# A change to a kernel

A Trainium2 kernel in Tile for eight cores. Each change is traced through the code before it is run; then its result is given, and at the end why.

## The inputs

From the reference program:

~~~python
kernel_name = 'mk_cond_resid_d2_seqx_r2_dbef81'
~~~

The reference program's inputs, by name, type and shape, before any split over the cores:

~~~text
x: bfloat16 [8, 512, 1024]
cond_2048: bfloat16 [8, 1024]
L0_cond_Wq: bfloat16 [16, 512, 32]
L0_cond_Wk: bfloat16 [16, 512, 32]
L0_cond_Wv: bfloat16 [16, 512, 32]
L0_cond_Wo: bfloat16 [512, 512]
L1_cond_coupling: bfloat16 [1024, 1024]
L1_cond_bias: bfloat16 [1024]
~~~

## The kernel

This version passes the check below. Lines that stand in the diff are not repeated here, as marked.

~~~python
import numpy as np
import concourse.bass as bass
from concourse import mybir
from concourse.masks import make_identity
F32 = mybir.dt.float32
F16 = mybir.dt.float16
BF = mybir.dt.bfloat16
ALU = mybir.AluOpType
ACTF = mybir.ActivationFunctionType
AX = mybir.AxisListType
P = 128
H = 0.01
# ... lines 13 to 23 stand in the diff
def p_coeffs():
    def step(q, k1, k2, k3, p):
        l1 = EPS * (q - BE * p)
        l2 = EPS * (q + H / 2 * k1 - BE * (p + H / 2 * l1))
        l3 = EPS * (q + H / 2 * k2 - BE * (p + H / 2 * l2))
        l4 = EPS * (q + H * k3 - BE * (p + H * l3))
        return p + H / 6 * (l1 + 2 * l2 + 2 * l3 + l4)
    eye = np.eye(5)
    return [step(*eye[i]) for i in range(5)]
def kernel(tc, ins, outs):
    nc = tc.nc
# ... lines 35 to 331 stand in the diff
~~~

## The check

Each version is built for the chip and then run in the instruction-level simulator with its race detector on. The run must end, and the outputs must be finite and agree with the reference within bounds. A version can fail by a data race, a semaphore race, a deadlock, NaN or inf, wrong values, a read of memory that it has not written, or a refusal by the build. The simulator fills memory that was never written with NaN and refuses most reads of bytes that still belong to an earlier tile. Tile gives a tile its slot at its first write; tiles of one tag take their slots in the order in which the code first writes them, while other ready work may be reordered; a deadlock over slots is found when the kernel is built. The race detector takes semaphore waits and drains, with what follows from them, as order. Queue order serves between TensorE's matmuls and transposes, except in the row-tile case below; on another engine it does not order a compute instruction's write after an earlier compute instruction's read, whatever the distance. It also counts as data races, when nothing orders them, two engines on one PSUM bank and 32-partition quadrant, reads included; two matmuls from different row tiles of one tiling mode into one bank and quadrant; and two Pool instructions in which different Q7 cores both read or both write the same 16 partitions, the cores being counted from each operand's start partition. A wait on an engine's compute instruction covers its earlier compute instructions. Most reads of SBUF or PSUM bytes last written under another tensor's name are refused, padding included.

## Change 1, to the kernel above

~~~diff
--- before.py
+++ after.py
@@ -13,11 +13,11 @@
 EPS = 0.08
 AL = 0.7
 BE = 0.8
-SG = 600.0
+NB = 8
+WC = 32
+WF = 64
 T_STEPS = 512
-NB = 8
-W = 32
-NW = T_STEPS // W
+NF = T_STEPS // WF
 def input_shard_spec():
     ax = ("core_a", "core_b", "hbm")
     return {"x": (ax, None, None), "cond_2048": (ax, None)}
@@ -35,297 +35,458 @@
     x, cond, out = ins["x"], ins["cond_2048"], outs[0]
     wq, wk, wv, wo = (ins["L0_cond_W" + c] for c in "qkvo")
     coup, bias = ins["L1_cond_coupling"], ins["L1_cond_bias"]
-    ca, cb1, cb2, cb3, rho = p_coeffs()
+    CA, _, _, _, RHO = p_coeffs()
+    SP = (1 + RHO) * (CA / 2) / 100.0
     V, A, G, PE, SY = nc.vector, nc.scalar, nc.gpsimd, nc.tensor, nc.sync
+    def mm(o, l, r, start=False, stop=False):
+        PE.matmul(o, l, r, start=start, stop=stop, skip_group_check=True)
+    def flat(t):
+        return t.rearrange("p b w -> p (b w)")
     with tc.sbuf_pool(name="const", bufs=1) as cp:
+        xs = cp.tile([P, 4, 1024], BF, name="xs")
+        wqkv = cp.tile([P, 3, 4, 32], BF, name="wqkv")
+        wos = cp.tile([P, 4, 512], BF, name="wos")
+        mrow = cp.tile([64, 1024], BF, name="mrow")
+        mb = cp.tile([P, NB], BF, name="mb")
+        bb = cp.tile([P, NB], BF, name="bb")
+        ct = cp.tile([P, NB, 1024], BF, name="ct")
+        for e in range(4):
+            (SY if e % 2 else A).dma_start(xs[:, e, :], x[0, e * P : (e + 1) * P, :])
+        for j, w_ in enumerate((wq, wk, wv)):
+            (G if j == 0 else SY if j == 1 else A).dma_start(wqkv[:, j, :, :], w_[1].rearrange("(e p) d -> p e d", p=P))
+        G.dma_start(mrow[0:33, :], cond[0:1, :].to_broadcast([33, 1024]))
+        SY.dma_start(wos[:], wo[:, :].rearrange("(b p) t -> p b t", p=P))
+        with nc.allow_non_contiguous_dma("small column loads"):
+            A.dma_start(mb[:], cond[0, :].rearrange("(b p) -> p b", p=P))
+            G.dma_start(bb[:], bias[:].rearrange("(b p) -> p b", p=P))
+        for b in range(NB):
+            SY.dma_start_transpose(out=ct[:, :, b * P : (b + 1) * P], in_=coup[b * P : (b + 1) * P, :])
         i32 = cp.tile([P, P], F32, name="i32")
         make_identity(nc, i32[:])
-        def ident(name, scale, dt):
+        def ident(name, scale, dt, eng=None):
             t = cp.tile([P, P], dt, name=name)
-            V.tensor_scalar(t[:], i32[:], float(scale), None, ALU.mult)
+            (eng or G).tensor_scalar(t[:], i32[:], float(scale), None, ALU.mult)
             return t
-        i16 = ident("i16", 1.0, F16)
-        ib = ident("ib", 1.0, BF)
-        ct = cp.tile([P, NB, 1024], BF, name="ct")
+        ib = ident("ib", 1.0, BF, V)
+        i16 = ident("i16", 1.0, F16, V)
+        sel = cp.tile([P, 32], F32, name="sel")
+        V.tensor_tensor(sel[:], i32[:, 0:32], i32[:, 32:64], ALU.add)
+        V.tensor_tensor(sel[:], sel[:], i32[:, 64:96], ALU.add)
+        selb = cp.tile([P, 32], BF, name="selb")
+        V.tensor_tensor(selb[:], sel[:], i32[:, 96:128], ALU.add)
+        kap = H * EPS * BE
+        GAM = H * 512 / 6
+        im = ident("im", -1.0, F16)
+        ip2 = ident("ip2", -kap / 2, F16)
+        ip4 = ident("ip4", -kap, F16)
+        iw1 = ident("iw1", 2.0**-9, F16)
+        iw2 = ident("iw2", 2.0**-8, F16)
+        hbias = cp.tile([P, 1], F32, name="hbias")
+        G.memset(hbias[:], H)
         x1 = cp.tile([P, NB, T_STEPS], F32, name="x1")
         uu = cp.tile([P, NB, T_STEPS], F32, name="uu")
-        mcol = cp.tile([P, NB], F32, name="mcol")
-        bcol = cp.tile([P, NB], F32, name="bcol")
-        with tc.sbuf_pool(name="att", bufs=1) as ap, tc.sbuf_pool(name="attw", bufs=2) as aw:
-            xs = ap.tile([P, 4, 1024], BF, name="xs")
-            for e in range(4):
-                (SY if e % 2 else A).dma_start(xs[:, e, :], x[0, e * P : (e + 1) * P, :])
-            wqkv = ap.tile([P, 3, 4, 32], BF, name="wqkv")
-            for j, w_ in enumerate((wq, wk, wv)):
-                SY.dma_start(wqkv[:, j, :, :], w_[1].rearrange("(e p) d -> p e d", p=P))
-            wos = ap.tile([P, 4, 512], BF, name="wos")
-            A.dma_start(wos[:], wo[:, :].rearrange("(b p) t -> p b t", p=P))
-            mrow = ap.tile([1, 1024], BF, name="mrow")
-            SY.dma_start(mrow[:], cond[0:1, :])
-            mb = ap.tile([P, NB], BF, name="mb")
-            bb = ap.tile([P, NB], BF, name="bb")
-            with nc.allow_non_contiguous_dma("small column loads"):
-                SY.dma_start(mb[:], cond[0, :].rearrange("(b p) -> p b", p=P))
-                SY.dma_start(bb[:], bias[:].rearrange("(b p) -> p b", p=P))
-            cn = ap.tile([P, NB, 1024], BF, name="cn")
-            for b in range(NB):
-                (SY if b % 2 else A).dma_start(cn[:, b, :], coup[b * P : (b + 1) * P, :])
-            V.tensor_copy(mcol[:], mb[:])
-            V.tensor_scalar(bcol[:], bb[:], -AL / BE, None, ALU.add)
-            brow = ap.tile([1, 1024], BF, name="brow")
-            V.tensor_scalar(brow[:], mrow[:], 1e30, -1e30, ALU.mult, ALU.add)
-            ones = ap.tile([1, P], BF, name="ones")
-            V.memset(ones[:], 1.0)
-            with tc.psum_pool(name="aps", bufs=2) as pp:
-                qT = ap.tile([32, 1024], F16, name="qT")
-                kT = ap.tile([32, 1024], F16, name="kT")
-                for j, (dst, sc) in enumerate(((qT, 1.0 / np.sqrt(32.0)), (kT, 1.0))):
-                    ps = pp.tile([P, 1024], F32, name="big")
-                    for hf in range(2):
-                        for e in range(4):
-                            PE.matmul(ps[0:32, hf * 512 : hf * 512 + 512], wqkv[:, j, e, :], xs[:, e, hf * 512 : hf * 512 + 512], start=(e == 0), stop=(e == 3))
-                    A.activation(dst[:], ps[0:32, :], ACTF.Copy, scale=float(sc))
-                vs = ap.tile([P, NB, 32], F16, name="vs")
-                psv = pp.tile([P, NB, 32], F32, name="hd", bufs=1)
-                for s in range(NB):
-                    for e in range(4):
-                        PE.matmul(psv[:, s, :], xs[:, e, s * P : (s + 1) * P], wqkv[:, 2, e, :], start=(s == 0 and e == 0), stop=(s == NB - 1 and e == 3), skip_group_check=True)
-                A.activation(vs[:], psv[:], ACTF.Copy)
-                psw = pp.tile([P, 1024], F32, name="big")
-                for j in range(16):
-                    b, r = divmod(j, 4)
-                    PE.matmul(psw[0:32, 0:512], ib[:, r * 32 : r * 32 + 32], wos[:, b, :], start=(j == 0), stop=(j == 15))
-                ws = ap.tile([32, 512], F16, name="ws")
-                A.activation(ws[:], psw[0:32, 0:512], ACTF.Copy)
-                hT = ap.tile([32, 1024], F16, name="hT")
-                for qb in range(NB):
-                    ps = pp.tile([P, 1024], F32, name="big")
-                    for hf in range(2):
-                        sl = slice(hf * 512, hf * 512 + 512)
-                        PE.matmul(ps[:, sl], qT[:, qb * P : (qb + 1) * P], kT[:, sl], start=True, stop=False)
-                        PE.matmul(ps[:, sl], ones[:], brow[:, sl], start=False, stop=True)
-                    nm = aw.tile([P, 1], F32, name="nm")
-                    V.tensor_reduce(nm[:], ps[:], axis=AX.X, op=ALU.max, negate=True)
-                    pr = aw.tile([P, 1024], F16, name="pr")
-                    rs = aw.tile([P, 1], F32, name="rs")
-                    A.activation(pr[:], ps[:], ACTF.Exp, bias=nm[:], accum_out=rs[:])
-                    pt = pp.tile([P, NB, P], F16, name="pt", bufs=2)
-                    for kb in range(NB):
-                        PE.transpose(pt[:, kb, :], pr[:, kb * P : (kb + 1) * P], i16[:])
-                    pts = aw.tile([P, NB, P], F16, name="pts")
-                    V.tensor_copy(pts[:], pt[:])
-                    ph = pp.tile([P, NB, 32], F32, name="hd", bufs=1)
-                    for kb in range(NB):
-                        PE.matmul(ph[:, 0, :], pts[:, kb, :], vs[:, kb, :], start=(kb == 0), stop=(kb == NB - 1))
-                    rr = aw.tile([P, 1], F32, name="rr")
-                    V.reciprocal(rr[:], rs[:])
-                    V.tensor_tensor(rr[:], rr[:], mcol[:, qb : qb + 1], ALU.mult)
-                    hn = aw.tile([P, 32], F16, name="hn")
-                    V.tensor_scalar(hn[:], ph[:, 0, :], rr[:], None, ALU.mult)
-                    pht = pp.tile([P, P], F16, name="pht", bufs=1)
-                    PE.transpose(pht[0:32, :], hn[:], i16[:])
-                    V.tensor_copy(hT[:, qb * P : (qb + 1) * P], pht[0:32, :])
-                    po = pp.tile([P, 1024], F32, name="big")
-                    for e in range(4):
-                        PE.matmul(po[:, e * P : (e + 1) * P], xs[:, e, qb * P : (qb + 1) * P], ib[:], start=(e == 0), stop=False, skip_group_check=True)
-                    PE.matmul(po[:, 0:512], hT[:, qb * P : (qb + 1) * P], ws[:], start=False, stop=True, skip_group_check=True)
-                    V.tensor_copy(x1[:, qb, :], po[:, 0:512])
-                    A.activation(uu[:, qb, :], po[:, 0:512], ACTF.Identity, bias=bcol[:, qb : qb + 1])
-                for kb in range(NB):
-                    pc = pp.tile([P, NB, P], BF, name="pt", bufs=2)
-                    for b in range(NB):
-                        PE.transpose(pc[:, b, :], cn[:, b, kb * P : (kb + 1) * P], ib[:])
-                    (V.tensor_copy if kb % 2 else A.copy)(ct[:, kb, :], pc[:].rearrange("p a b -> p (a b)"))
-        i32a = ident("i32a", ca / SG, F32)
-        i32s = ident("i32s", 1.0 / 6.0, F32)
-        ib2 = ident("ib2", 2.0, F16)
-        ib3 = ident("ib3", 3.0, F16)
-        ibm = ident("ibm", -1.0, F16)
-        ibm6 = ident("ibm6", -6.0, F16)
-        dq = ident("dq", -H * EPS / 2 / SG, BF)
-        dq2 = ident("dq2", -H * EPS / SG, BF)
-        dp = ident("dp", H * EPS / 2 * BE, BF)
-        dp2 = ident("dp2", H * EPS * BE, BF)
-        dk1 = ident("dk1", -H * EPS * H / 4, BF)
-        dk2 = ident("dk2", -H * EPS * H / 2, BF)
-        db = [ident(f"db{i}", c, BF) for i, c in enumerate((cb1, cb2, cb3, cb1 + cb2 + cb3))]
-        with tc.sbuf_pool(name="st", bufs=1) as sp, tc.sbuf_pool(name="tmp", bufs=2) as tp, \
-                tc.sbuf_pool(name="kk", bufs=2) as kp, tc.psum_pool(name="ps", bufs=1) as pp, \
-                tc.sbuf_pool(name="ob", bufs=1) as op:
-            W1 = W + 1
-            NA = 3
-            atiles = []
-            for i in range(NA):
-                t = sp.tile([P, NB, W1], F32, name=f"a{i}")
-                V.memset(t[:], 0.0)
-                atiles.append(t)
-            rt = sp.tile([P, NB, W1], F32, name="rt")
-            V.memset(rt[:], float(rho))
-            V.memset(rt[:, :, 0:1], 0.0)
-            acnt = [0]
-            def new_a():
-                t = atiles[acnt[0] % NA]
-                acnt[0] += 1
+        mcol = cp.tile([P, NB, 1], F32, name="mcol")
+        bcol = cp.tile([P, NB, 1], F32, name="bcol")
+        V.tensor_copy(mcol[:, :, 0], mb[:])
+        V.tensor_scalar(bcol[:, :, 0], bb[:], -AL / BE, None, ALU.add)
+        hT = cp.tile([32, 1024], F16, name="hT")
+        ws = cp.tile([32, 512], F16, name="ws")
+        with tc.sbuf_pool(name="att", bufs=1) as ap, tc.sbuf_pool(name="attw", bufs=3) as aw, tc.psum_pool(name="aps", bufs=2) as pp:
+            qa = ap.tile([64, 1024], F16, name="qa")
+            qb_ = ap.tile([66, 1024], F16, name="qb")
+            ka = ap.tile([66, 1024], F16, name="ka")
+            G.memset(qa[32:64, :], 0.0)
+            G.memset(qa[32:33, :], 32768.0)
+            G.memset(qb_[32:64, :], 0.0)
+            G.memset(qb_[32:33, :], 32768.0)
+            G.memset(ka[32:64, :], 0.0)
+            G.memset(ka[64:66, :], 1.0)
+            G.memset(ka[64:65, :], 32768.0)
+            anyf = ap.tile([64, 1], F32, name="anyf")
+            V.tensor_reduce(anyf[32:33, :], mrow[32:33, :], axis=AX.X, op=ALU.max)
+            V.tensor_scalar(ka[32:33, :], mrow[32:33, :], anyf[32:33, :], 60000.0, ALU.subtract, ALU.mult)
+            vs = ap.tile([P, NB, 64], F16, name="vs")
+            G.memset(vs[:, :, 32:64], 1.0)
+            isq = float(1.0 / np.sqrt(32.0))
+            pw = pp.tile([P, 512], F32, name="mid")
+            ps = pp.tile([P, 1024], F32, name="big")
+            for hf in range(2):
+                for e in range(4):
+                    mm(ps[0:64, hf * 512 : hf * 512 + 512], wqkv[:, 0:2, e, :].rearrange("p j d -> p j d"), xs[:, e, hf * 512 : hf * 512 + 512], start=(e == 0), stop=(e == 3))
+            for hf in range(2):
+                sl = slice(hf * 512, hf * 512 + 512)
+                A.activation(ka[0:32, sl], ps[32:64, sl], ACTF.Copy)
+                V.tensor_scalar(qa[0:32, sl], ps[0:32, sl], isq, None, ALU.mult)
+            for b in range(4):
+                mm(pw[0:32, :], selb[:], wos[:, b, :], start=(b == 0), stop=(b == 3))
+            A.activation(ws[:], pw[0:32, :], ACTF.Copy)
+            pv = pp.tile([P, 512], F32, name="mid")
+            pvv = pv[:, 0:256].rearrange("p (s d) -> p s d", d=32)
+            for s in range(NB):
+                for e in range(4):
+                    mm(pvv[:, s, :], xs[:, e, s * P : (s + 1) * P], wqkv[:, 2, e, :], start=(s == 0 and e == 0), stop=(s == NB - 1 and e == 3))
+            A.activation(vs[:, :, 0:32], pvv, ACTF.Copy)
+            G.tensor_copy(qb_[0:32, :], qa[0:32, :])
+            nm = ap.tile([P, NB], F32, name="nm")
+            nmh = ap.tile([P, NB, 2], F16, name="nmh")
+            def smax(qb):
+                ps = pp.tile([P, 1024], F32, name="big")
+                for hf in range(2):
+                    sl = slice(hf * 512, hf * 512 + 512)
+                    mm(ps[:, sl], qa[:, qb * P : (qb + 1) * P], ka[0:64, sl], start=True, stop=True)
+                V.tensor_reduce(nm[:, qb : qb + 1], ps[:], axis=AX.X, op=ALU.max, negate=True)
+            def mrows(hf):
+                s4 = slice(hf * 4, hf * 4 + 4)
+                V.tensor_scalar(nmh[:, s4, 0], nm[:, s4], 1.0 / 32768, None, ALU.mult)
+                V.scalar_tensor_tensor(nmh[:, s4, 1], nmh[:, s4, 0], -32768.0, nm[:, s4], ALU.mult, ALU.add)
+                pr = pp.tile([P, 512], F32, name="row", bufs=1)
+                for j in range(4):
+                    mm(pr[0:2, j * P : (j + 1) * P], nmh[:, hf * 4 + j, :], i16[:], start=(j == 0), stop=(j == 3))
+                A.activation(qb_[64:66, hf * 512 : hf * 512 + 512], pr[0:2, :], ACTF.Copy)
+            hts = {}
+            def st(hf, kb):
+                pst = pp.tile([P, 512], F32, name="mid")
+                mm(pst[:], ka[:, kb * P : (kb + 1) * P], qb_[:, hf * 512 : hf * 512 + 512], start=True, stop=True)
+                pT = aw.tile([P, 512], F16, name="pT")
+                A.activation(pT[:], pst[:], ACTF.Exp)
+                return pT
+            def hv(hf, kb, pT):
+                if kb == 0:
+                    hts[hf] = pp.tile([64, 512], F32, name="ht", bufs=1)
+                mm(hts[hf][:], vs[:, kb, :], pT[:], start=(kb == 0), stop=(kb == NB - 1))
+                if kb == NB - 1:
+                    sl = slice(hf * 512, hf * 512 + 512)
+                    rc = aw.tile([32, 512], F32, name="rc")
+                    V.reciprocal(rc[:], hts[hf][32:64, :])
+                    V.tensor_tensor(rc[:], rc[:], mrow[0:32, sl], ALU.mult)
+                    V.tensor_tensor(hT[:, sl], hts[hf][0:32, :], rc[:], ALU.mult)
+            for j in range(4):
+                smax(j)
+            mrows(0)
+            pend = None
+            for j in range(4):
+                smax(4 + j)
+                for kb in (2 * j, 2 * j + 1):
+                    pT = st(0, kb)
+                    if pend:
+                        hv(*pend)
+                    pend = (0, kb, pT)
+            mrows(1)
+            for kb in range(NB):
+                pT = st(1, kb)
+                hv(*pend)
+                pend = (1, kb, pT)
+            hv(*pend)
+        with tc.sbuf_pool(name="sm", bufs=2) as sm, tc.sbuf_pool(name="cw", bufs=2) as cw, \
+                tc.sbuf_pool(name="fw", bufs=2) as fw, tc.sbuf_pool(name="ob", bufs=2) as ob, \
+                tc.psum_pool(name="ps", bufs=1) as pp, tc.sbuf_pool(name="st", bufs=1) as sp:
+            W2 = WC + 2
+            rot = {}
+            def persist(name, n, wid, col=None):
+                ts = []
+                for i in range(n):
+                    t = sp.tile([P, NB, wid], F32, name=f"{name}{i}")
+                    G.memset(t[:], 0.0)
+                    ts.append(t)
+                rot[name] = [ts, 0]
+            def nxt(name):
+                r = rot[name]
+                t = r[0][r[1] % len(r[0])]
+                r[1] += 1
                 return t
-            def flat(t):
-                return t[:].rearrange("p b w -> p (b w)")
-            q_end = sp.tile([P, NB, W1], F32, name="qinit")
-            p_end = sp.tile([P, NB, W1], F32, name="pinit")
-            for b in range(NB):
-                V.tensor_scalar(q_end[:, b, :], rt[:, b, :], 0.0, mcol[:, b : b + 1], ALU.mult, ALU.add)
-            V.tensor_scalar(flat(p_end), flat(q_end), -AL / BE, None, ALU.add)
-            V.tensor_scalar(flat(q_end), flat(q_end), SG, None, ALU.mult)
-            qg, pg = q_end, p_end
-            def bc(ap_):
-                return ap_.to_broadcast([P, NB, W])
-            def guess(src, name):
-                d = tp.tile([P, NB, 1], F32, name="d" + name)
-                G.tensor_tensor(d[:], src[:, :, W : W + 1], src[:, :, 0:1], ALU.subtract)
-                g = tp.tile([P, NB, W], F32, name="g" + name)
-                G.tensor_tensor(g[:], src[:, :, 0:W], d[:].to_broadcast([P, NB, W]), ALU.add)
-                return g
-            def mm_ident(ps, lhs, mov, first=False, last=False):
-                PE.matmul(ps, lhs[:], mov, start=first, stop=last, skip_group_check=True)
-            def cmm(R, T, n):
-                per = 512 // (n)
+            persist("a0_", 2, W2)
+            persist("a2_", 2, W2)
+            persist("b0_", 2, W2)
+            persist("b2_", 2, W2)
+            persist("af_", 2, WF + 1)
+            rt = sp.tile([P, NB, W2], F32, name="rt")
+            G.memset(rt[:], float(RHO))
+            G.memset(rt[:, :, 0:2], 0.0)
+            def x1chunk(w):
+                xc = pp.tile([P, NB, WF], F32, name="xc")
+                r0 = (w % 2) * WF
+                for b in range(NB):
+                    mm(xc[:, b, :], xs[r0 : r0 + WF, w // 2, b * P : (b + 1) * P], ib[r0 : r0 + WF, r0 : r0 + WF], start=(b == 0))
+                    mm(xc[:, b, :], hT[:, b * P : (b + 1) * P], ws[:, w * WF : (w + 1) * WF], stop=(b == NB - 1))
+                sl = slice(w * WF, (w + 1) * WF)
+                if w == 0:
+                    V.tensor_tensor(uu[:, :, sl], xc[:], bcol[:].to_broadcast([P, NB, WF]), ALU.add)
+                    A.activation(x1[:, :, sl], xc[:], ACTF.Copy)
+                else:
+                    A.activation(x1[:, :, sl], xc[:], ACTF.Copy)
+                    G.tensor_tensor(uu[:, :, sl], x1[:, :, sl], bcol[:].to_broadcast([P, NB, WF]), ALU.add)
+            def cmm(R, T):
+                for k in range(NB):
+                    for m in range(NB):
+                        mm(R[:, m, :], ct[:, k, m * P : (m + 1) * P], T[:, k, :], start=False)
+            S = {}
+            tm0 = sm.tile([P, NB, 1], F16, name="tm0")
+            A.activation(tm0[:], mcol[:], ACTF.Tanh)
+            Rc = pp.tile([P, NB, WC], F32, name="Rc", bufs=2)
+            for k in range(NB):
                 for m in range(NB):
-                    for k in range(NB):
-                        PE.matmul(R[:, m], ct[:, k, m * P : (m + 1) * P], T[:, k], start=(m % per == 0 and k == 0), stop=False, skip_group_check=True)
-            def calc_a(sq, coef, a):
-                A.activation(a[:, :, 1:W1], sq, ACTF.Copy, scale=float(-coef), bias=float(1.0 + H))
-            for w in range(NW):
-                usl = uu[:, :, w * W : (w + 1) * W]
-                gq = guess(qg, "q")
-                gp = guess(pg, "p")
-                r = tp.tile([P, NB, W], F16, name="r")
-                G.tensor_tensor(r[:], usl, gp[:], ALU.subtract)
-                T = tp.tile([P, NB, W], F16, name="T1")
-                A.activation(T[:], gq[:], ACTF.Tanh, scale=1.0 / SG)
-                sq = tp.tile([P, NB, W], F32, name="sq")
-                A.activation(sq[:], gq[:], ACTF.Square, scale=float(np.sqrt(2.0 / 3.0 / SG**3)))
-                a = new_a()
-                calc_a(sq[:], H * SG * 1.5, a)
-                q3 = tp.tile([P, NB, W], F16, name="q3")
-                V.tensor_tensor(q3[:], sq[:], gq[:], ALU.mult)
-                S = pp.tile([P, NB, W1], F32, name="S")
-                mm_ident(S[:, :, 0:1], i32s, qg[:, :, W : W + 1], first=True)
-                mm_ident(S[:, :, 1:W1], i16, r[:])
-                mm_ident(S[:, :, 1:W1], i16, q3[:])
-                for m in range(NB):
-                    for k in range(NB):
-                        PE.matmul(S[:, m, 1:W1], ct[:, k, m * P : (m + 1) * P], T[:, k, :], start=False, stop=(m == NB - 1 and k == NB - 1), skip_group_check=True)
-                qA = tp.tile([P, NB, W1], F32, name="qA")
-                V.tensor_tensor_scan(flat(qA), flat(a), flat(S), 0.0, ALU.mult, ALU.add)
-                s1 = SG / 6.0
-                Q = qA[:, :, 0:W]
-                T = tp.tile([P, NB, W], F16, name="T1")
-                A.activation(T[:], Q, ACTF.Tanh, scale=1.0 / s1)
-                sq = tp.tile([P, NB, W], F32, name="sq")
-                A.activation(sq[:], Q, ACTF.Square, scale=float(1.0 / s1 / np.sqrt(3.0)))
-                a = new_a()
-                calc_a(sq[:], 3 * H, a)
-                R = pp.tile([P, NB, W], F32, name="R1")
-                for m in range(NB):
-                    for k in range(NB):
-                        PE.matmul(R[:, m, :], ct[:, k, m * P : (m + 1) * P], T[:, k, :], start=(m == 0 and k == 0), stop=False, skip_group_check=True)
-                mm_ident(R[:], i16, r[:], last=True)
-                mt = tp.tile([P, NB, W], F32, name="mt")
-                V.scalar_tensor_tensor(mt[:], sq[:], 1.0, Q, ALU.subtract, ALU.mult)
-                k1 = kp.tile([P, NB, W], F16, name="k1")
-                V.scalar_tensor_tensor(k1[:], mt[:], -1.0 / s1, R[:], ALU.mult, ALU.add)
-                wv_ = kp.tile([P, NB, W], F16, name="wv")
-                V.scalar_tensor_tensor(wv_[:], a[:, :, 1:W1], 1.0, k1[:], ALU.add, ALU.mult)
-                v = tp.tile([P, NB, W], F16, name="v")
-                V.scalar_tensor_tensor(v[:], a[:, :, 1:W1], 1.0, Q, ALU.subtract, ALU.mult)
-                S = pp.tile([P, NB, W1], F32, name="S")
-                mm_ident(S[:, :, 0:1], i32, q_end[:, :, W : W + 1], first=True)
-                mm_ident(S[:, :, 1:W1], ib3, wv_[:])
-                mm_ident(S[:, :, 1:W1], ibm6, v[:], last=True)
-                qB = tp.tile([P, NB, W1], F32, name="qB")
-                V.tensor_tensor_scan(flat(qB), flat(a), flat(S), 0.0, ALU.mult, ALU.add)
-                Sp = pp.tile([P, NB, W1], F32, name="Sp")
-                mm_ident(Sp[:, :, 0:1], i32, p_end[:, :, W : W + 1], first=True)
-                mm_ident(Sp[:, :, 1:W1], i32a, qB[:, :, 0:W])
-                mm_ident(Sp[:, :, 1:W1], db[3], k1[:], last=True)
-                pB = tp.tile([P, NB, W1], F32, name="pB")
-                V.tensor_tensor_scan(flat(pB), flat(rt), flat(Sp), 0.0, ALU.mult, ALU.add)
-                Q = qB[:, :, 0:W]
-                gs = tp.tile([P, NB, 3, W], F32, name="gs")
-                V.scalar_tensor_tensor(gs[:, :, 0, :], k1[:], SG * H / 2, Q, ALU.mult, ALU.add)
-                V.scalar_tensor_tensor(gs[:, :, 1, :], wv_[:], SG * H / 4, Q, ALU.mult, ALU.add)
-                V.scalar_tensor_tensor(gs[:, :, 2, :], wv_[:], SG * H / 2, Q, ALU.mult, ALU.add)
-                T = tp.tile([P, NB, 4, W], F16, name="T4")
-                A.activation(T[:, :, 0, :], Q, ACTF.Tanh, scale=1.0 / SG)
-                A.activation(T[:, :, 1:4, :], gs[:], ACTF.Tanh, scale=1.0 / SG)
-                sq = tp.tile([P, NB, W], F32, name="sq")
-                A.activation(sq[:], Q, ACTF.Square, scale=float(1.0 / SG / np.sqrt(3.0)))
-                a = new_a()
-                calc_a(sq[:], 3 * H, a)
-                r = tp.tile([P, NB, W], F16, name="r")
-                G.tensor_tensor(r[:], usl, pB[:, :, 0:W], ALU.subtract)
-                qh = tp.tile([P, NB, W], F16, name="qh")
-                G.tensor_copy(qh[:], Q)
-                ph = tp.tile([P, NB, W], F16, name="ph")
-                G.tensor_copy(ph[:], pB[:, :, 0:W])
-                R = pp.tile([P, NB, 4, W], F32, name="R4")
-                for hb in range(2):
-                    bs = slice(hb * 4, hb * 4 + 4)
-                    for m in range(hb * 4, hb * 4 + 4):
-                        for k in range(NB):
-                            PE.matmul(R[:, m], ct[:, k, m * P : (m + 1) * P], T[:, k], start=(m % 4 == 0 and k == 0), stop=False, skip_group_check=True)
-                    for i in range(4):
-                        mm_ident(R[:, bs, i, :], i16, r[:, bs, :])
-                    for i in (1, 2, 3):
-                        mm_ident(R[:, bs, i, :], dq if i < 3 else dq2, qh[:, bs, :])
-                        mm_ident(R[:, bs, i, :], dp if i < 3 else dp2, ph[:, bs, :])
-                    mm_ident(R[:, bs, 2, :], dk1, k1[:, bs, :])
-                    mm_ident(R[:, bs, 3, :], dk2, k1[:, bs, :], last=True)
-                v = tp.tile([P, NB, W], F16, name="v")
-                V.scalar_tensor_tensor(v[:], a[:, :, 1:W1], 1.0, Q, ALU.subtract, ALU.mult)
-                ks = []
-                qi = Q
-                for i in range(4):
-                    if i:
-                        sq = tp.tile([P, NB, W], F32, name="sq")
-                        A.activation(sq[:], qi, ACTF.Square, scale=float(1.0 / SG / np.sqrt(3.0)))
-                    mt = tp.tile([P, NB, W], F32, name="mt")
-                    V.scalar_tensor_tensor(mt[:], sq[:], 1.0, qi, ALU.subtract, ALU.mult)
-                    kt = kp.tile([P, NB, W], F16, name=f"f{i}")
-                    V.scalar_tensor_tensor(kt[:], mt[:], -1.0 / SG, R[:, :, i, :], ALU.mult, ALU.add)
-                    ks.append(kt)
-                    if i < 3:
-                        qn = tp.tile([P, NB, W], F32, name="qi")
-                        V.scalar_tensor_tensor(qn[:], kt[:], SG * H * (0.5 if i < 2 else 1.0), Q, ALU.mult, ALU.add)
-                        qi = qn[:]
-                S = pp.tile([P, NB, W1], F32, name="S")
-                mm_ident(S[:, :, 0:1], i32, q_end[:, :, W : W + 1], first=True)
-                mm_ident(S[:, :, 1:W1], ibm, v[:])
-                for i in range(4):
-                    mm_ident(S[:, :, 1:W1], i16 if i in (0, 3) else ib2, ks[i][:], last=(i == 3))
-                qF = tp.tile([P, NB, W1], F32, name="qF")
-                V.tensor_tensor_scan(flat(qF), flat(a), flat(S), 0.0, ALU.mult, ALU.add)
-                Sp = pp.tile([P, NB, W1], F32, name="Sp")
-                mm_ident(Sp[:, :, 0:1], i32, p_end[:, :, W : W + 1], first=True)
-                mm_ident(Sp[:, :, 1:W1], i32a, Q)
-                for i in range(3):
-                    mm_ident(Sp[:, :, 1:W1], db[i], ks[i][:], last=(i == 2))
-                pF = tp.tile([P, NB, W1], F32, name="pF")
-                V.tensor_tensor_scan(flat(pF), flat(rt), flat(Sp), 0.0, ALU.mult, ALU.add)
-                qg, pg, q_end, p_end = qB, pB, qF, pF
-                c4, off = divmod(w, 4)
-                if off == 0:
-                    yb = op.tile([P, NB, P], BF, name="yb", bufs=2)
-                V.scalar_tensor_tensor(yb[:, :, off * W : (off + 1) * W], qF[:, :, 1:W1], 1.0 / SG, x1[:, :, w * W : (w + 1) * W], ALU.mult, ALU.add)
-                if off == 3:
-                    po = pp.tile([P, 1024], BF, name="po")
-                    for b in range(NB):
-                        PE.transpose(po[:, b * P : (b + 1) * P], yb[:, b, :], ib[:])
-                    mine = op.tile([P, 1024], BF, name="mine", bufs=2)
-                    A.copy(mine[:], po[:])
-                    every = op.tile([P, 8, 1024], BF, name="every", bufs=2)
-                    with tc.collective(replica_groups=[list(range(8))], shared_outs=[every[:]], sems=1) as cc:
-                        (recv,) = cc.sems
-                        cc.remote_dma_broadcast_einops(every[:], mine[:], remote_sem=recv, repeat="R p f -> S p R f")
-                        cc.wait_inc(recv, 16, acquire=[every[:]])
-                    for b in range(8):
-                        (SY if b % 2 else A).dma_start(out[b, c4 * P : (c4 + 1) * P, :], every[:, b, :])
+                    mm(Rc[:, m, 0:1], ct[:, k, m * P : (m + 1) * P], tm0[:, k, :], start=(k == 0 and m == 0), stop=(k == NB - 1 and m == NB - 1))
+            pin = sm.tile([P, NB, 1], F32, name="pin", bufs=3)
+            V.tensor_scalar(pin[:], mcol[:], (1 - CA / 2) / SP, -AL / BE / SP, ALU.mult, ALU.add)
+            e0t = sm.tile([P, NB, 1], F32, name="ee")
+            V.scalar_tensor_tensor(e0t[:], pin[:], -SP, Rc[:, :, 0:1], ALU.mult, ALU.add)
+            qin = sm.tile([P, NB, 1], F32, name="qin", bufs=3)
+            V.tensor_scalar(qin[:], mcol[:], 100.0, None, ALU.mult)
+            qfin = sm.tile([P, NB, 1], F32, name="qfin")
+            V.tensor_copy(qfin[:], mcol[:])
+            S["pin"], S["qend"], S["qf"] = pin, qin[:], qfin[:]
+            S["co"] = None
+            SQS = float(np.sqrt(2.0 / 3.0 / 1e6))
+            def u_of(j):
+                return uu[:, :, j * WC : (j + 1) * WC]
+            def c_pre_a(j):
+                G16 = cw.tile([P, NB, WC], F16, name="G16")
+                if j == 0:
+                    G.tensor_copy(G16[:], qin[:].to_broadcast([P, NB, WC]))
+                else:
+                    Q0 = S["Q0"]
+                    d = sm.tile([P, NB, 1], F32, name="dG")
+                    G.tensor_tensor(d[:], Q0[:, :, W2 - 1 : W2], Q0[:, :, 1:2], ALU.subtract)
+                    G.tensor_tensor(G16[:], Q0[:, :, 1 : WC + 1], d[:].to_broadcast([P, NB, WC]), ALU.add)
+                sq0 = cw.tile([P, NB, WC], F16, name="sq0")
+                A.activation(sq0[:], G16[:], ACTF.Square, scale=SQS)
+                a0 = nxt("a0_")
+                A.activation(a0[:, :, 2:W2], sq0[:], ACTF.Copy, scale=-150.0 * H, bias=1.0 + H)
+                ee0 = cw.tile([P, NB, WC], F16, name="ee0")
+                V.tensor_tensor(ee0[:], sq0[:], G16[:], ALU.mult)
+                S["a0"], S["ee0"] = a0, ee0
+            def c_pre_b(j):
+                x0 = cw.tile([P, NB, WC], F32, name="x0")
+                if j == 0:
+                    e = e0t
+                    V.tensor_tensor(x0[:], u_of(0), e[:].to_broadcast([P, NB, WC]), ALU.add)
+                else:
+                    c16, PA = S["c16"], S["PA"]
+                    e = sm.tile([P, NB, 1], F32, name="ee")
+                    f = sm.tile([P, NB, 1], F32, name="ef")
+                    G.tensor_tensor(e[:], c16[:, :, WC - 1 : WC], c16[:, :, 0:1], ALU.subtract)
+                    G.tensor_scalar(f[:], PA[:, :, W2 - 1 : W2], -SP, None, ALU.mult)
+                    G.tensor_tensor(e[:], e[:], f[:], ALU.add)
+                    G.tensor_tensor(x0[:], u_of(j), c16[:], ALU.add)
+                    G.tensor_tensor(x0[:], x0[:], e[:].to_broadcast([P, NB, WC]), ALU.add)
+                b0 = nxt("b0_")
+                V.tensor_tensor(b0[:, :, 2:W2], x0[:], S["ee0"][:], ALU.add)
+                S["b0"] = b0
+            def new_f(w):
+                f = {"w": w}
+                f["q16"] = fw.tile([P, NB, WF], F16, name="q16")
+                f["p16"] = fw.tile([P, NB, WF], F16, name="p16")
+                f["r16"] = fw.tile([P, NB, WF], F16, name="r16")
+                return f
+            def c1(j, f):
+                b0, a0, pin = S["b0"], S["a0"], S["pin"]
+                qi = sm.tile([P, NB, 1], F32, name="qi", bufs=3)
+                if j % 2 and S["co"] is not None:
+                    V.tensor_tensor(qi[:], S["qend"], S["co"][:], ALU.add)
+                else:
+                    V.tensor_copy(qi[:], S["qend"])
+                V.tensor_copy(b0[:, :, 1:2], qi[:])
+                Q0 = cw.tile([P, NB, W2], F32, name="Q0")
+                V.tensor_tensor_scan(flat(Q0[:]), flat(a0[:]), flat(b0[:]), 0.0, ALU.mult, ALU.add)
+                T33 = cw.tile([P, NB, WC + 1], F16, name="T33")
+                A.activation(T33[:], Q0[:, :, 1:W2], ACTF.Tanh, scale=0.01)
+                V.tensor_copy(Q0[:, :, 0:1], pin[:])
+                Tm = cw.tile([P, NB, WC], F16, name="Tm")
+                V.tensor_tensor(Tm[:], T33[:, :, 0:WC], T33[:, :, 1 : WC + 1], ALU.add)
+                Rc = pp.tile([P, NB, WC], F32, name="Rc", bufs=2)
+                for k in range(NB):
+                    for m in range(NB):
+                        mm(Rc[:, m, :], ct[:, k, m * P : (m + 1) * P], Tm[:, k, :], start=(k == 0 and m == 0), stop=(k == NB - 1 and m == NB - 1))
+                S["Q0"], S["Rc"], S["qi"] = Q0, Rc, qi
+            def c1b(j, f):
+                Q0 = S["Q0"]
+                Qb = Q0[:, :, 1 : WC + 1]
+                PA = cw.tile([P, NB, W2], F32, name="PA")
+                V.tensor_tensor_scan(flat(PA[:])[:, 1:], flat(rt[:])[:, 1:], flat(Q0[:])[:, :-1], 0.0, ALU.mult, ALU.add)
+                off = (j % 2) * WC
+                tA = f["p16"][:, :, off : off + WC]
+                G.tensor_scalar(tA, PA[:, :, 1 : WC + 1], -SP, None, ALU.mult)
+                r16 = f["r16"][:, :, off : off + WC]
+                G.tensor_tensor(r16, u_of(j), tA, ALU.add)
+                sq = cw.tile([P, NB, WC], F16, name="sq")
+                A.activation(sq[:], Qb, ACTF.Square, scale=SQS)
+                m_ = cw.tile([P, NB, WC], F16, name="m_")
+                V.scalar_tensor_tensor(m_[:], sq[:], -H * EPS / 100, Qb, ALU.add, ALU.mult)
+                a2 = nxt("a2_")
+                A.activation(a2[:, :, 2:W2], sq[:], ACTF.Exp, scale=-150.0 * H, bias=hbias[:])
+                g = cw.tile([P, NB, WC], F32, name="g")
+                A.activation(g[:], sq[:], ACTF.Copy, scale=-75.0 * H, bias=1.0 + H / 2)
+                rm = cw.tile([P, NB, WC], F16, name="rm")
+                V.tensor_tensor(rm[:], m_[:], r16, ALU.add)
+                S["PA"], S["a2"], S["g"], S["rm"] = PA, a2, g, rm
+            def c2(j, f):
+                c16 = cw.tile([P, NB, WC], F16, name="c16")
+                A.activation(c16[:], S["Rc"][:], ACTF.Copy, scale=0.5)
+                t = cw.tile([P, NB, WC], F16, name="t")
+                V.tensor_tensor(t[:], c16[:], S["rm"][:], ALU.add)
+                b2 = nxt("b2_")
+                V.tensor_tensor(b2[:, :, 2:W2], t[:], S["g"][:], ALU.mult)
+                V.tensor_copy(b2[:, :, 1:2], S["qi"][:])
+                Q2 = cw.tile([P, NB, W2], F32, name="Q2")
+                V.tensor_tensor_scan(flat(Q2[:]), flat(S["a2"][:]), flat(b2[:]), 0.0, ALU.mult, ALU.add)
+                off = (j % 2) * WC
+                A.activation(f["q16"][:, :, off : off + WC], Q2[:, :, 1 : WC + 1], ACTF.Copy, scale=0.01)
+                dq = sm.tile([P, NB, 1], F32, name="dq")
+                V.tensor_tensor(dq[:], Q2[:, :, W2 - 1 : W2], S["Q0"][:, :, W2 - 1 : W2], ALU.subtract)
+                pin = sm.tile([P, NB, 1], F32, name="pin", bufs=3)
+                V.scalar_tensor_tensor(pin[:], dq[:], WC / 3.0, S["PA"][:, :, W2 - 1 : W2], ALU.mult, ALU.add)
+                S["c16"], S["pin"], S["qend"] = c16, pin, Q2[:, :, W2 - 1 : W2]
+                if j % 2:
+                    qc = sm.tile([P, NB, 1], F32, name="qc", bufs=3)
+                    G.tensor_copy(qc[:], Q2[:, :, W2 - 1 : W2])
+                    f["qc"] = qc
+            TH = [1 - CA / 2, 1 - CA / 2 - H * EPS / 2, 1 - CA / 2 - H * EPS / 2, 1 - CA / 2 - H * EPS]
+            def f_q(f, i):
+                if i == 0:
+                    q = f["q16"]
+                else:
+                    q = fw.tile([P, NB, WF], F16, name="qi16")
+                    V.scalar_tensor_tensor(q[:], f["R"][:], H if i == 3 else H / 2, f["q16"][:], ALU.mult, ALU.add)
+                T = fw.tile([P, NB, WF], F16, name="Tf")
+                A.activation(T[:], q[:], ACTF.Tanh)
+                f["q"], f["T"] = q, T
+            def f_k(f, i):
+                k = fw.tile([P, NB, WF], F16, name=f"k{i}")
+                A.activation(k[:], f["R"][:], ACTF.Copy, scale=GAM)
+                f[f"k{i}"] = k
+            def f_mm(f, i):
+                R = pp.tile([P, NB, WF], F32, name="R", bufs=2)
+                mm(R[:], i16[:], f["r16"][:], start=True)
+                if i:
+                    mm(R[:], (ip4 if i == 3 else ip2)[:], f["p16"][:])
+                cmm(R, f["T"])
+                f["Rn"] = R
+            def f_m(f, i):
+                q = f["q"]
+                sq = fw.tile([P, NB, WF], F16, name="sqf")
+                A.activation(sq[:], q[:], ACTF.Square, scale=float(1 / np.sqrt(3.0)))
+                m_ = fw.tile([P, NB, WF], F16, name="mf")
+                V.scalar_tensor_tensor(m_[:], sq[:], -float(TH[i]), q[:], ALU.add, ALU.mult)
+                mm(f["Rn"][:], im[:], m_[:], stop=True)
+                f["R"] = f["Rn"]
+                if i == 0:
+                    am = fw.tile([P, NB, WF], F16, name="am")
+                    V.tensor_scalar(am[:], sq[:], -3 * H, H, ALU.mult, ALU.add)
+                    v = fw.tile([P, NB, WF], F16, name="v")
+                    V.tensor_tensor(v[:], am[:], q[:], ALU.mult)
+                    a = nxt("af_")
+                    A.activation(a[:, :, 1:], am[:], ACTF.Copy, bias=1.0)
+                    f["v"], f["a"] = v, a
+            def f_S(f):
+                Sp = pp.tile([P, 2, 512], F32, name="S")
+                f["S"] = Sp
+                for h in range(2):
+                    sv = Sp[:, h, 0 : 4 * (WF + 1)].rearrange("p (b w) -> p b w", w=WF + 1)
+                    bs = slice(4 * h, 4 * h + 4)
+                    mm(sv[:, :, 1:], iw1[:], f["k0"][:, bs, :], start=True)
+                    mm(sv[:, :, 1:], iw2[:], f["k1"][:, bs, :])
+                    mm(sv[:, :, 1:], iw2[:], f["k2"][:, bs, :])
+                    mm(sv[:, :, 1:], im[:], f["v"][:, bs, :])
+                    mm(sv[:, :, 1:], iw1[:], f["k3"][:, bs, :])
+                    mm(sv[:, :, 0:1], i32[:], S["qf"][:, bs, :], stop=True)
+                f["qF"] = fw.tile([P, NB, WF + 1], F32, name="qF", bufs=3)
+                S["qf"] = f["qF"][:, :, WF : WF + 1]
+            def f_scan(f, h):
+                bs = slice(4 * h, 4 * h + 4)
+                V.tensor_tensor_scan(flat(f["qF"][:, bs, :]), flat(f["a"][:, bs, :]), f["S"][:, h, 0 : 4 * (WF + 1)], 0.0, ALU.mult, ALU.add)
+            def f_E(f):
+                co = sm.tile([P, NB, 1], F32, name="co", bufs=3)
+                V.scalar_tensor_tensor(co[:], f["qF"][:, :, WF : WF + 1], 100.0, f["qc"][:], ALU.mult, ALU.subtract)
+                if S["co"] is not None:
+                    V.tensor_tensor(co[:], co[:], S["co"][:], ALU.subtract)
+                S["co"] = co
+            def f_y(f):
+                w = f["w"]
+                yb = ob.tile([P, NB, WF], BF, name="yb")
+                G.tensor_tensor(yb[:], f["qF"][:, :, 1:], x1[:, :, w * WF : (w + 1) * WF], ALU.add)
+                f["yb"] = yb
+            def f_out(f):
+                w, yb = f["w"], f["yb"]
+                po = pp.tile([WF, 1024], BF, name="po")
+                for b in range(NB):
+                    PE.transpose(po[:, b * P : (b + 1) * P], yb[:, b, :], ib[:])
+                mine = ob.tile([WF, 1024], BF, name="mine")
+                A.activation(mine[:], po[:], ACTF.Copy)
+                every = ob.tile([WF, 8, 1024], BF, name="every")
+                with tc.collective(replica_groups=[list(range(8))], shared_outs=[every[:]], sems=1) as cc:
+                    (recv,) = cc.sems
+                    cc.remote_dma_broadcast_einops(every[:], mine[:], remote_sem=recv, repeat="R p f -> S p R f")
+                    cc.wait_inc(recv, 16, acquire=[every[:]])
+                f["every"] = every
+            def f_store(f):
+                w = f["w"]
+                SY.dma_start(out[:, w * WF : (w + 1) * WF, :].rearrange("b t n -> t b n"), f["every"][:])
+            c_pre_a(0)
+            x1chunk(0)
+            c_pre_b(0)
+            F1 = None
+            F2 = None
+            F3 = None
+            for w in range(NF + 3):
+                a, b = 2 * w, 2 * w + 1
+                c = w < NF
+                fn = new_f(w) if c else None
+                if c:
+                    c1(a, fn)
+                if F1:
+                    f_q(F1, 1)
+                if c:
+                    c1b(a, fn)
+                    c_pre_a(b)
+                if F1:
+                    f_mm(F1, 1)
+                if c:
+                    c2(a, fn)
+                if F1:
+                    f_k(F1, 0)
+                    f_m(F1, 1)
+                if c:
+                    c_pre_b(b)
+                if F2:
+                    f_scan(F2, 0)
+                if F1:
+                    f_q(F1, 2)
+                    f_mm(F1, 2)
+                if F2:
+                    f_scan(F2, 1)
+                    f_E(F2)
+                    f_y(F2)
+                if F1:
+                    f_k(F1, 1)
+                    f_m(F1, 2)
+                if w + 1 < NF:
+                    x1chunk(w + 1)
+                if c:
+                    c1(b, fn)
+                if F1:
+                    f_q(F1, 3)
+                if c:
+                    c1b(b, fn)
+                    if b + 1 < 2 * NF:
+                        c_pre_a(b + 1)
+                if F1:
+                    f_mm(F1, 3)
+                if c:
+                    c2(b, fn)
+                    if b + 1 < 2 * NF:
+                        c_pre_b(b + 1)
+                if F1:
+                    f_k(F1, 2)
+                    f_m(F1, 3)
+                if F2:
+                    f_out(F2)
+                if c:
+                    f_q(fn, 0)
+                    f_mm(fn, 0)
+                    f_m(fn, 0)
+                if F1:
+                    f_k(F1, 3)
+                    f_S(F1)
+                if F3:
+                    f_store(F3)
+                F3, F2, F1 = F2, F1, fn
~~~

### Trace

1. Hunks in order.
 - Constants: `W`, `SG` go; `WC = 32`, `WF = 64`, `NF = 8` come in.
 - Loads: `xs`, `wqkv`, `wos`, `mrow` (rows 0..32), `mb`, `bb` move to `const`. `ct` is filled by eight `dma_start_transpose` on SY instead of PE transposes.
 - Identities: `ib`, `i16`, `im`, `ip2`, `ip4`, `iw1`, `iw2`, `selb`, `hbias`.
 - Attention: scores are computed twice, untransposed for the max (`big`) and transposed for the exponent (`mid`), with augmented rows in `qa`, `qb_`, `ka`; PSUM tags `mid`, `big`, `row`, `ht`.
 - Solver: coarse chunks of 32 (`c_*`), fine chunks of 64 (`f_*`), software-pipelined through `F1`, `F2`, `F3`; PSUM tags `xc`, `Rc`, `R`, `S`, `po`.
 - Output: 64-row `mine`/`every`, stored one trip later.

2. Does PSUM fit? Attention: `mid` 2 banks, `big` 2×2, `row` 1, `ht` 1, total 8. Solver: `xc` 8·64·4 = 2048 B, 1; `Rc` 2; `R` 2; `S` 4096 B, 2; `po` 1024·2 B, 1; total 8. Both are exactly full. SBUF in the solver is roughly 70 K const, 21 K `cw`, 33 K `fw`, 39 K `ob`, 14 K `st`, near 177 K, far from 208 K.

3. Are the loads legal? The transposes take bf16 from DRAM, 128 rows, issued on SY alone. The Trainium skill (DMA) warns of two transposing streams; there is one. `ct[p,k,b*128+r] = coup[b*128+r,k*128+p]` is the layout the old PE transposes made. The three-dimensional destination rests on the builder's interpretation.

4. Are all contracted rows written? `ka`: 0:32 by ScalarE, 32:64 memset, row 32 by VectorE, 64:66 memset to 1 and then row 64 to 32768. `qb_`: 0:32 by a Pool copy, 32:64 memset, 64:66 by `mrows(hf)`. `st(0, …)` comes after `mrows(0)`, `st(1, …)` after `mrows(1)`. `mrow` is read only in rows 0:33. The Pool memsets on one tile's rows share start partition 32 or 64, so the same cores serve them.

5. Is the mask finite? `(m - max)*60000` gives 0 or -60000 for a 0/1 mask, inside fp16; times 32768 it is about -2e9 in fp32, exponent 0. The max row splits into `nm/32768` and the remainder, and `ka` rows 32768 and 1 rebuild it. The key holding the maximum gives exp near 1, so the ones columns of `vs` sum to a positive value before `V.reciprocal`. No NaN here.

6. Can attention slots deadlock? `ht` has one buffer: `hv(0,7,…)` runs in trip kb = 0 of the second half and reads it out; `hv(1,0,…)` writes the next one after that. `mid` frees at each Exp; `pT` has 3 slots and one is pending. Closed.

7. `ps[0:64]` uses `wqkv[:, 0:2, e, :]`, 64 stationary columns in two runs. ScalarE reads rows 32:64 and VectorE rows 0:32, different quadrants, and dependencies serialise a bank anyway. `rc` and `mrow[0:32]` both start at partition 0.

8. `x1chunk`: could it be a row-tile conflict? For w = 1, r0 = 64: `xs[64:128, …]` with `ib[64:128, 64:128]`, K = 64 at row 64, then `hT[:, …]`, K = 32 at row 0, into the same `xc` bank. The stated rule concerns different row tiles of one tiling mode; 64-row and 32-row tiles are different modes. All K = 64 matmuls of a chunk share r0, and the next chunk waits for the read-out of the single buffer. It closes on that wording, though it stays the riskiest access. Bits: only b = 0 starts, clearing the bank, so later columns overwrite and then add, as the Trainium skill (PSUM) states.

9. Coarse scan, j = 0. `a0`, `b0` are memset; columns 2:34 are written, `b0` column 1 gets `qi`. Flat scan: column 0 gives 0, column 1 gives qi, 2..33 the steps. Then Q0 column 0 takes `pin`. The `PA` scan begins at flat index 1, leaving PA[0,0] unwritten; reads use 1:33 and column 33 only. `rt` columns 0 and 1 are zero, so column 1 becomes pin and no block leaks into the next.

10. Scaling. With Q = 100q, sq = q²/150; `-150*H*sq` is -Hq², and `sq*G16` is (2/3)q³·100·H. `SP*PA` is p - (CA/2)q, matching `pin` and `TH`. Sum weights: GAM·2⁻⁹ = H/6, GAM·2⁻⁸ = H/3. `am = H - 3H·q²/3 = H(1-q²)`; subtracting `v` gives the linearised recursion. These agree with the old stages. The old second coarse sweep is replaced by midpoint correction plus `co`; accuracy cannot be fully traced, but the fine stage still uses RK4 and one linearised scan.

11. `R` slots. In trip w: R1, R2, R3 of F1, then R0 of the new chunk. R2 overwrites R0's slot after `f_k(F1, 0)`; R3 overwrites R1's after `f_k(F1, 1)`; the new R0 takes R2's after `f_k(F1, 2)`; next trip's R1 takes R3's after `f_k(F1, 3)`. Each read precedes in program order.

12. Fine scan. `f_S` in trip 1 reads `qfin`; trip 2 reads chunk 0's `qF`, scanned earlier in that trip. `start=True` on columns 1: clears each bank; column 0 finds clear bits and overwrites. `v` has two slots: chunk 1's is written in trip 1 before chunk 0's is read, chunk 2's in trip 2 after. `af_` rotates two: chunk 2 reuses chunk 0's after `f_scan` in trip 2. `qF`, `qc`, `co` have three.

13. Last trips. Chunk 7 is F1 at w = 8, F2 at 9, F3 at 10; the loop ends at 10, so `f_store` runs for all eight. `every` has two slots: chunk 0's store is at w = 3, chunk 2's broadcast at w = 4. Each core issues the same order, and `wait_inc(recv, 16, …)` precedes the store.

14. Operand legality: GpSimd touches only SBUF (`x1`, `c16`, `PA`, `Q0`); no VectorE instruction has two PSUM tensors; transposes keep BF; PSUM writes come only from TensorE.

15. No certain fault was met. The riskiest new access is the odd-chunk `xc` accumulation, closed by the two matmuls belonging to different tiling modes; behind it stand the transpose destination shape and the coarse solver's accuracy. The forecast is a pass.

Verdict before the run: it passes the check (chance of passing: 69 in 100).

### Result

The version was refused by the build.

~~~text
AssertionError: matmul: the stationary operand (lhsT) lowers to [[384, 128], [128, 2], [1, 32]], which must be a [K, M] pattern with exactly one free dimension (got 3 dims including the partition dim); slice or rearrange lhsT so its free dims merge (the compiler back end: "RHS AP can only have one free dimension")
~~~

## Trying a fix

The message refuses a stationary operand lowered to [[384, 128], [128, 2], [1, 32]]. `wqkv` is `[P, 3, 4, 32]`: a row holds 3·4·32 = 384 elements, `j` steps 4·32 = 128 and `e` steps 32. The joined Q/K matmul that the change brings in passes `wqkv[:, 0:2, e, :]`, so its two runs of 32 columns lie 128 elements apart and cannot merge; the `rearrange("p j d -> p j d")` changes nothing. Step 7 saw the two runs but not the rule against them. A repair must put Q and K of one `e` side by side. Storing the tile as `[P, 4, 3, 32]` gives 64 contiguous columns and keeps the joined matmul; a staging copy would only add an instruction. The load and the V matmul must take the new index order. The other printed stationary operands each have one free run.

~~~diff
--- before.py
+++ after.py
@@ -45,5 +45,5 @@
     with tc.sbuf_pool(name="const", bufs=1) as cp:
         xs = cp.tile([P, 4, 1024], BF, name="xs")
-        wqkv = cp.tile([P, 3, 4, 32], BF, name="wqkv")
+        wqkv = cp.tile([P, 4, 3, 32], BF, name="wqkv")
         wos = cp.tile([P, 4, 512], BF, name="wos")
         mrow = cp.tile([64, 1024], BF, name="mrow")
@@ -54,5 +54,5 @@
             (SY if e % 2 else A).dma_start(xs[:, e, :], x[0, e * P : (e + 1) * P, :])
         for j, w_ in enumerate((wq, wk, wv)):
-            (G if j == 0 else SY if j == 1 else A).dma_start(wqkv[:, j, :, :], w_[1].rearrange("(e p) d -> p e d", p=P))
+            (G if j == 0 else SY if j == 1 else A).dma_start(wqkv[:, :, j, :], w_[1].rearrange("(e p) d -> p e d", p=P))
         G.dma_start(mrow[0:33, :], cond[0:1, :].to_broadcast([33, 1024]))
         SY.dma_start(wos[:], wo[:, :].rearrange("(b p) t -> p b t", p=P))
@@ -113,5 +113,5 @@
             for hf in range(2):
                 for e in range(4):
-                    mm(ps[0:64, hf * 512 : hf * 512 + 512], wqkv[:, 0:2, e, :].rearrange("p j d -> p j d"), xs[:, e, hf * 512 : hf * 512 + 512], start=(e == 0), stop=(e == 3))
+                    mm(ps[0:64, hf * 512 : hf * 512 + 512], wqkv[:, e, 0:2, :].rearrange("p j d -> p (j d)"), xs[:, e, hf * 512 : hf * 512 + 512], start=(e == 0), stop=(e == 3))
             for hf in range(2):
                 sl = slice(hf * 512, hf * 512 + 512)
@@ -125,5 +125,5 @@
             for s in range(NB):
                 for e in range(4):
-                    mm(pvv[:, s, :], xs[:, e, s * P : (s + 1) * P], wqkv[:, 2, e, :], start=(s == 0 and e == 0), stop=(s == NB - 1 and e == 3))
+                    mm(pvv[:, s, :], xs[:, e, s * P : (s + 1) * P], wqkv[:, e, 2, :], start=(s == 0 and e == 0), stop=(s == NB - 1 and e == 3))
             A.activation(vs[:, :, 0:32], pvv, ACTF.Copy)
             G.tensor_copy(qb_[0:32, :], qa[0:32, :])
~~~

The stationary pattern becomes [[384, 128], [1, 64]], one free dimension, with Q in output rows 0:32 and K in 32:64 as before. The tile keeps its 384 elements per row, and the three loads still fill disjoint columns. The build stopped early, so later faults may be hidden: the three-dimensional transpose destination, the `xc` accumulation from two row sizes, and the accuracy of the new solver. These keep the chance moderate. Chance of passing: 60 in 100.

The patched version passed the check.

The run confirms the new `wqkv` layout: the build accepts the joined matmul and the outputs agree with the reference. It was not run on a chip. The patch cures the fault for the check and gives up no part of the change. "A repair must put Q and K of one `e` side by side" holds only for a joined matmul; two separate matmuls would also meet the rule. The forecast's hidden faults did not appear.

## Why change 1 failed

The rule comes from the build's message: a stationary operand is a [K, M] pattern with exactly one free dimension. Two adjacent dimensions such as these, of 2 and 32 elements, merge into one only where the outer step equals the inner count times the inner step. The kernel before the change kept to it by slicing one `j` and one `e` at a time, `wqkv[:, j, e, :]`, which leaves a single run of `d`.

On a chip. The build refuses this version, so no program exists and nothing reaches a chip.

The trace in hindsight. Step 7 had the operand in view, with its 64 columns "in two runs", and moved on to the quadrants that the readers touch. It assumed unchecked that a stationary operand may consist of two separate runs. Step 14, under the heading of operand legality, looked at GpSimd, VectorE inputs, transposes and PSUM writers, but not at matmul operand patterns.

Step 15 put the risk elsewhere. The patched version leaves `x1chunk`, the transpose destination and the coarse solver as they were and passes, so none of those three fails the check.

To carry over. When a change fuses two weight slices into one matmul, write out the stationary operand's [step, count] list from the tile's shape. Check that the outer step equals the inner count times the inner step, so that one free dimension remains.
